# A change to a kernel

A Trainium2 kernel in raw Bass. Each change is traced through the code before it is run; then its result is given, and at the end why.

## The inputs

From the reference program:

~~~python
kernel_name = 'mk_hybrid_d1_jaxref_r4_0f58e4'
~~~

The reference program's inputs, by name, type and shape:

~~~text
L0_attn_a_x: float32 [32, 512, 256]
L0_attn_a_ln1_g: float32 [256]
L0_attn_a_ln1_b: float32 [256]
L0_attn_a_w_qkv: float32 [256, 768]
L0_attn_a_b_qkv: float32 [768]
L0_attn_a_w_out: float32 [256, 256]
L0_attn_a_b_out: float32 [256]
L0_attn_a_ln2_g: float32 [256]
L0_attn_a_ln2_b: float32 [256]
L0_attn_a_w1: float32 [256, 1024]
L0_attn_a_b1: float32 [1024]
L0_attn_a_w2: float32 [1024, 256]
L0_attn_a_b2: float32 [256]
L0_attn_b_Wq: float32 [256, 256]
L0_attn_b_bq: float32 [256]
L0_attn_b_Wk: float32 [256, 256]
L0_attn_b_bk: float32 [256]
L0_attn_b_Wv: float32 [256, 256]
L0_attn_b_bv: float32 [256]
L0_attn_b_Wo: float32 [256, 256]
L0_attn_b_bo: float32 [256]
L0_ffn_expert_embeddings: float32 [8, 256]
L0_ffn_first_linear: float32 [8, 512, 256]
L0_ffn_second_linear: float32 [8, 256, 512]
~~~

## The kernel

This version passes the check below. Parts that the changes do not touch are left out, as marked.

~~~python
from contextlib import ExitStack
import concourse.bass as bass
from concourse import mybir
F32 = mybir.dt.float32
F32R = mybir.dt.float32r
BF16 = mybir.dt.bfloat16
U32 = mybir.dt.uint32
ACT = mybir.ActivationFunctionType
ALU = mybir.AluOpType
AX = mybir.AxisListType
P = 128
NB, T, C = 32, 512, 256
TT = T // P
CT = C // P
NH, HD = 16, 16
NPAIR = NH // 2
# ... lines 17 to 19 left out
KPAD = BUCKET + T
NE, TOPK, EI = 8, 2, 512
# ... lines 22 to 30 left out
        for name, bank in jobs:
# ... lines 32 to 37 left out
        bank, k = self.of[job]
# ... lines 39 to 41 left out
class Chain:
    def __init__(self, sem, engine, per, passed):
        self.sem, self.engine, self.per, self.passed, self.n, self.i = sem, engine, per, passed, 0, 0
    def start(self, i):
        self.i, self.n = i, 0
    def link(self, ins):
        self.n += 1
        assert self.n <= self.per, "more links than per"
        ins.then_inc(self.sem, 1)
        self.engine.wait_ge(self.sem, self.i * self.per + self.n)
    def end(self):
        assert self.n == self.per, f"links: {self.n}, per: {self.per}"
def apart(engine, passed):
    engine.sem_inc(passed, 1)
# ... lines 56 to 68 left out
def stack(sp, QS, KS, kcol, parts, bounce, S, i):
# ... lines 70 to 75 left out
    for blk, (q, k) in enumerate((("q_hi", "k_hi"), ("q_hi", "k_lo"), ("q_lo", "k_hi"))):
        for e in range(2):
            to = 3 * HD * e + HD * blk
            by_head = {n: bounce[n[0]][n.endswith("lo") * 1].rearrange("(a e d) n -> e d a n", e=2, d=HD)[e] for n in (q, k)}
            sp.dma_start(QS[to:to + HD, e::2, :].bitcast(F32), by_head[q]).then_inc(S["stacked"], 16)
            sp.dma_start(KS[to:to + HD, :, kcol:kcol + T].bitcast(F32), by_head[k]).then_inc(S["stacked"], 16)
def statistics(nc, chain, src, st, mv, ready):
    for t in range(TT):
        ins = nc.vector.bn_stats(st[:, t, :], src[:, t, :])
    chain.link(ins)
    apart(chain.engine, chain.passed)
# ... lines 87 to 92 stand in the diff
    for t in range(TT):
        ins = engine.tensor_scalar(dst[:, t, :], src[:, t, :], mv[:, t, 0:1], rs[:, t:t + 1],
                                      ALU.subtract, ALU.mult)
    return ins
def transposes(nc, dst, src, c, ident):
    for t in range(TT):
        ins = nc.tensor.transpose(dst[:, t * P:(t + 1) * P], src[:, t, c * P:(c + 1) * P], ident[:])
# ... lines 100 to 105 left out
    b["idx"] = sb("idx", [P, TOPK * TT], U32)
    return b
TOP_LINKS, WEIGHT_LINKS, RANK_LINKS = 11, 5, 2 + 8 + 3
# ... lines 109 to 111 left out
def take_logits(nc, dve, b, J, bank, full, free, n):
    k = J.bank("logit")
    dve.wait_ge(full[k], J.turn(n, "logit"))
    nc.vector.tensor_copy(b["lg"][:], bank[k][:, 0:TT * NE].rearrange("p (t e) -> p t e", e=NE)).then_inc(free[k], 1)
    dve.wait_ge(free[k], J.drained(n, "logit"))
def route_top(nc, link, b, w, k):
    V = nc.vector
    src, eq, o, m, pm = (b["lg2"] if k else b["lg"]), b["eq"], b["o"], b["m"], b["pm"]
# ... lines 120 to 126 left out
def route_gap(nc, b, S):
    nc.vector.tensor_tensor(b["gap"][:], b["m"][:, 1, :], b["m"][:, 0, :], ALU.subtract).then_inc(S["gap_ready"], 1)
def route_weights(nc, dve, link, b, S, i):
    V = nc.vector
# ... lines 131 to 139 left out
def route_ranks(nc, dve, link, b, w, J, bank, full, free, n, S, i, tab, part=None):
    V = nc.vector
    o, p, rank, slot, r, s, kept, prod = (b[k] for k in ("o", "p", "rank", "slot", "r", "s", "kept", "prod"))
    cum = J.bank("cum")
    if part in (None, 0):
        dve.wait_ge(full[cum], J.turn(n, "cum"))
        link(V.tensor_tensor(rank[:], bank[cum][:, 0:TT * NE].rearrange("p (t e) -> p t e", e=NE),
                             b["carry"][:].unsqueeze(1).broadcast_to([P, TT, NE]), ALU.add))
        V.tensor_tensor(b["carry"][:], bank[cum][:, TT * NE:TT * NE + NE], b["carry"][:], ALU.add).then_inc(free[cum], 1)
        link(V.tensor_tensor(slot[:], rank[:], w["base"][:], ALU.add))
    for k in range(TOPK):
        if part in (None, k + 1):
            for what, dst in ((rank, r), (slot, s)):
                link(V.tensor_tensor(prod[:], o[:, k, :, :], what[:], ALU.mult))
                link(V.tensor_reduce(dst[:, k, :], prod[:], AX.X, ALU.add))
    if part in (None, 2):
        link(V.tensor_scalar(kept[:], r[:], 1.0, None, ALU.is_ge))
        link(V.scalar_tensor_tensor(kept[:], r[:], float(CAP), kept[:], ALU.is_le, ALU.mult))
        link(V.tensor_scalar(r[:], kept[:], -BIG, BIG, ALU.mult, ALU.add))
        V.tensor_tensor(tab["w"][:, bass.ds(i * TOPK * TT, TOPK * TT)].rearrange("p (k t) -> p k t", t=TT),
                        p[:], kept[:], ALU.mult)
        V.tensor_tensor(b["idx"][:].rearrange("p (k t) -> p k t", t=TT), s[:], r[:], ALU.add).then_inc(S["idx_ready"], 1)
# ... lines 162 to 168 left out
def count_picks(nc, pe, b, w, J, bank, full, free, S, i, turn=None):
# ... lines 170 to 178 left out
def logits(nc, pe, zT, wr, J, bank, full, free, i, passed=None):
# ... lines 180 to 192 left out
    nc.gpsimd.tensor_copy(tab["idx"][:, bass.ds(i * TOPK * TT, TOPK * TT)], b["idx"][:])
# ... lines 194 to 205 left out
        ins = nc.tensor.matmul(bank[n][0:width, 0:C], VT[:, c, lo:lo + width], wv[:, c, :], start=c == 0, stop=c == CT - 1)
# ... lines 207 to 211 left out
        ins = nc.tensor.matmul(bank[n][:], w[:, c, m * P:(m + 1) * P], XT[:, c, lo:lo + T], start=c == 0, stop=c == CT - 1)
# ... lines 213 to 252 left out
def semaphore(nc, used, name):
    used.append(nc.alloc_semaphore(name))
# ... lines 255 to 259 left out
def sems(nc, used, prefix, names):
    return {n: semaphore(nc, used, f"{prefix}_{n}") for n in names.split()}
# ... lines 262 to 265 left out
    for dst, src in loads:
# ... lines 267 to 283 left out
def after(engine, sem, value):
    if not isinstance(value, int) or value > 0:
        engine.wait_ge(sem, value)
def stack_half(sp, QS, KS, half, bounce, sem, kcol=0):
    by_head = {k: v.rearrange("s (f a e d) n -> s f e d a n", f=2, e=2, d=HD) for k, v in bounce.items()}
    for blk, (q, k) in enumerate(((0, 0), (0, 1), (1, 0))):
        for e in range(2):
            to = 3 * HD * e + HD * blk
            sp.dma_start(QS[to:to + HD, 8 * half + e:8 * half + 8:2, :].bitcast(F32), by_head["q"][q, half, e]).then_inc(sem, 16)
            sp.dma_start(KS[to:to + HD, 4 * half:4 * half + 4, kcol:kcol + T].bitcast(F32), by_head["k"][k, half, e]).then_inc(sem, 16)
HALF_DMAS = 12
NKT, QW = 5, 3 * BUCKET
def queries_of(kt):
    q0, q1 = max(0, P * kt - BUCKET), min(T, P * kt + 2 * BUCKET)
# ... lines 298 to 308 stand in the diff
    on_banks += [(("f1", m), 7) for m in range(FT)] + [(("f2", q), 5 + q) for q in range(2)]
    JM = Turns(on_banks)
    AT = {job: u for u, job, _ in MISC}
    JS = Turns([(("s", k), 2 + k % 2) for k in range(TT * NPAIR)])
    JA = Turns([(("st", u), u % 2) for u in range(STEPS)])
# ... lines 314 to 318 left out
    def sb(name, shape, dt=F32):
        return ctx.enter_context(nc.sbuf_tensor("l_" + name, shape, dt))
    bank, full, free = banks(nc, ctx, used, "l")
# ... lines 322 to 332 left out
    st = {k: sb("st" + k, [P, TT, 6]) for k in "FOC"}
    mv = {k: sb("mv" + k, [P, TT, 2]) for k in "FOC"}
# ... lines 335 to 337 left out
    hT = sb("hT", [P, CT, KPAD])
    parts = [sb(f"parts{n}", [P, 2, T], F32R) for n in range(2)]
    QS, KS = ([sb(f"{n}{p}", [P, heads, width], F32R) for p in range(2)] for n, heads, width in
              (("QS", NH, T), ("KS", NPAIR, KPAD)))
    VP = [sb(f"VP{p}", [P, NKT, NH, 2 * HD]) for p in range(2)]
    nm, mT = sb("nm", [P, TT, NH]), sb("mT", [NH // 2, T], F32R)
# ... lines 344 to 346 left out
    nT = sb("nT", [P, CT, T])
    y, res, z = sb("y", [P, TT, C]), sb("res", [P, TT, C]), sb("z", [P, TT, C])
    G = [parts[m // 2][:, m % 2, :].bitcast(F32) for m in range(4)]
# ... lines 350 to 356 stand in the diff
    bounce, bounced = d["bounce"], [S["bounced0"], S["bounced1"]]
    stacked, m_in = [S["stacked0"], S["stacked1"]], [S["m_in0"], S["m_in1"]]
# ... lines 359 to 372 left out
    block = ctx.enter_context(nc.Block())
    @block.sync
# ... lines 375 to 381 stand in the diff
        def row_of_maxima(f, buf, s):
            sp.dma_start(QS[buf][STACK:STACK + 1, 8 * f:8 * f + 8, :].bitcast(F32), mT[:, :].bitcast(F32)).then_inc(m_in[f], 16)
# ... lines 384 to 386 left out
        def bounce_part(n, m):
            drained(n, ("qk", m))
            sp.dma_start(bounce["qk"[m // 2]][:, (m % 2) * P:(m % 2 + 1) * P, :].rearrange("s p n -> p s n"),
                         parts[m % 2][:].bitcast(F32)).then_inc(bounced[m % 2], 16)
        def period(i, p, on_now):
            n = i + 2
            if "C" in on_now:
                for q in range(2):
                    drained(n - 1, ("f2", q))
                sp.dma_start(rows(d["x1"], i - 2), res[:]).then_inc(S["x1_out"], 16)
# ... lines 397 to 400 left out
            if "A" in on_now:
                drained(n, ("mT", 1))
                row_of_maxima(1, p, i)
            if "F" in on_now:
                sp.wait_ge(S["t0_ready"], i + 3)
                apart(sp, S["sp_passed"])
                sp.dma_start(rows(d["x2"], i + 2), x[:]).then_inc(S["t0_out"], 16)
            if "O" in on_now:
                if isinstance(i, int) and i == 1:
                    sp.wait_ge(S["cleared"], CLEARED)
# ... lines 411 to 417 left out
                sp.dma_start(res[:], rows(a["x"], i - 1)).then_inc(S["x_again"], 16)
            if "F" in on_now:
                if not isinstance(i, int) or i + 3 < NB:
                    sp.wait_ge(S["hh_ready"], i + 3)
# ... lines 422 to 424 left out
                    sp.dma_start(x[:], rows(a["x"], i + 3)).then_inc(S["x_in"], 16)
# ... lines 426 to 435 left out
            if "S" in on_now:
                drained(n, ("mT", 0))
# ... lines 438 to 441 left out
        sp.wait_ge(S["cleared"], CLEARED)
        for k in range(2):
            sp.wait_ge(bounced[k], 32 * NB)
    @block.gpsimd
# ... lines 446 to 451 stand in the diff
        chain_f = Chain(S["poolF_own"], pool, 5, S["pool_passed"])
        chain_r = Chain(S["poolR_own"], pool, 1, S["pool_passed"])
        chain_o = Chain(S["poolO_own"], pool, 1, S["pool_passed"])
        chain_c = Chain(S["poolC_own"], pool, 1, S["pool_passed"])
        pool.wait_ge(S["weights"], LOADED)
        def everywhere(bias):
            return bias[:].unsqueeze(1).broadcast_to([P, TT, C])
        def period(i, p, on_now):
# ... lines 460 to 462 left out
            if "F" in on_now:
                chain_f.start(i + 2)
                pool.wait_ge(S["statsF"], i + 3)
# ... lines 466 to 473 left out
                V.tensor_tensor(r[:, 1, :], u[:, 1, :], half[:], ALU.pow).then_inc(S["rstdF"], 1)
# ... lines 475 to 491 left out
    def _(act):
        A = nc.scalar
        act.wait_ge(S["weights"], LOADED)
        act.wait_ge(S["consts"], 1)
        def copy(n, job, dst, height=P, func=ACT.Copy, **more):
# ... lines 497 to 499 left out
        def period(i, p, on_now):
            n = i + 2
            for u in range(STEPS + FT + 1):
                slot, e = u // 2, u % 2
                if "A" in on_now and u < STEPS:
# ... lines 505 to 508 left out
                    act.wait_ge(full[e], JA.turn(i, ("st", u)))
# ... lines 510 to 526 left out
                for m in range(4):
                    if u == AT["qk", m] and "F" in on_now:
                        k = JM.bank(("qk", m))
                        after(act, bounced[m % 2], 16 * (2 * (i + 2) + m // 2))
                        act.wait_ge(full[k], JM.turn(n, ("qk", m)))
                        A.activation(parts[m % 2][:, 0, :], bank[k][:], ACT.Identity, bias=bqk[:, m:m + 1]).then_inc(S["hi_ready"], 1)
                if u in (12, 21, 31, 41) and "A" in on_now:
                    g = u // 10 - 1
                    if g == 0:
# ... lines 536 to 542 stand in the diff
                    m = u - STEPS
                    if m < 2 and "F" in on_now:
                        act.wait_ge(bounced[m], 32 * (i + 3))
                    copy(n, ("f1", m), G[m % 4], func=ACT.Gelu, bias=bf1[:, m:m + 1])
        periods(act, period)
    @block.vector
    def _(dve):
        V = nc.vector
# ... lines 551 to 561 stand in the diff
        dve.wait_ge(S["zeroed"], 2)
        for p in range(2):
            V.memset(VP[p][:, :, :, HD:HD + 1], 1.0)
        dve.wait_ge(S["weights"], LOADED)
# ... lines 566 to 570 left out
        V.tensor_scalar(bqk[:, 0:CT], bqk[:, 0:CT], HD ** -0.5, None, ALU.mult).then_inc(S["consts"], 1)
        dve.wait_ge(S["consts"], 1)
        def add_bias(i, p, q):
# ... lines 574 to 576 left out
            tiles = [t for t in (2 * q, 2 * q + 1) if t < NKT]
# ... lines 578 to 582 left out
        def period(i, p, on_now):
            n = i + 2
            for u in range(STEPS + FT + 1):
                for k in max_jobs(u) if "S" in on_now else ():
                    if k == 0 and "A" in on_now:
                        dve.wait_ge(full[JM.bank(("mT", 0))], JM.turn(n - 1, ("mT", 0)))
                    if k == 16 and "A" in on_now:
                        dve.wait_ge(full[JM.bank(("mT", 1))], JM.turn(n, ("mT", 1)))
# ... lines 591 to 594 left out
                for q in range(3):
                    if u == AT["v", q] and "S" in on_now:
                        add_bias(i, 1 - p, q)
                if "F" in on_now:
                    if u == 1:
# ... lines 600 to 609 stand in the diff
                        for t in range(TT):
                            ins = V.tensor_scalar(hh[:, t, :], x[:, t, :], rs["F"][:, 1, t:t + 1], None, ALU.mult)
                        ins.then_inc(S["hh_ready"], 1)
                    for m in range(4):
                        if u == AT["qk", m]:
                            at = JM.bank(("qk", m))
                            dve.wait_ge(S["hi_ready"], 4 * (i + 2) + m + 1)
                            V.scalar_tensor_tensor(parts[m % 2][:, 1, :], bank[at][:], bqk[:, m:m + 1],
                                                   parts[m % 2][:, 0, :].bitcast(F32), ALU.add, ALU.subtract).then_inc(free[at], 1)
                if "O" in on_now:
# ... lines 620 to 639 left out
                    if u == 24:
                        dve.wait_ge(S["rstdO"], i)
                        normalize(nc, y, h2, mv["O"], rs["O"][:, 0, :]).then_inc(S["h2_ready"], 1)
                    if u == STEPS + FT:
                        dve.wait_ge(S["res_ready"], i)
                        for q in range(2):
                            at = JM.bank(("f2", q))
                            dve.wait_ge(full[at], JM.turn(n, ("f2", q)))
                            V.tensor_tensor(res[:, 2 * q:2 * q + 2, :], bank[at][:].rearrange("p (t n) -> p t n", t=2),
                                            res[:, 2 * q:2 * q + 2, :], ALU.add).then_inc(free[at], 1)
                            dve.wait_ge(free[at], JM.drained(n, ("f2", q)))
                if "C" in on_now:
# ... lines 652 to 658 stand in the diff
                        normalize(nc, res, z, mv["C"], rs["C"][:, 0, :]).then_inc(S["z_ready"], 1)
                    if u == AT["logit"]:
                        take_logits(nc, dve, b, JM, bank, full, free, n)
                    if u in (AT["logit"], AT["logit"] + 1):
                        route_top(nc, chain_c.link, b, w, u - AT["logit"])
                    if u == AT["logit"] + 2:
                        route_gap(nc, b, S)
                    if u == AT["logit"] + 4:
                        route_weights(nc, dve, chain_c.link, b, S, i - 2)
                    if AT["cum"] <= u < AT["cum"] + 3:
                        route_ranks(nc, dve, chain_c.link, b, w, JM, bank, full, free, n, S, i - 2, tab, u - AT["cum"])
            if isinstance(i, int) and i == 1:
                dve.wait_ge(S["cleared"], CLEARED)
        periods(dve, period)
    @block.tensor
    def _(pe):
        M = nc.tensor
        open_banks(pe, free)
        pe.wait_ge(S["weights"], LOADED)
        pe.wait_ge(S["consts"], 1)
# ... lines 679 to 682 left out
        def scores(i, p, u):
# ... lines 684 to 686 left out
            pe.wait_ge(free[e], JA.turn(i, ("st", u)))
# ... lines 688 to 813 left out
def phase_experts(nc, ctx, used, a, d, prefix):
# ... lines 815 to 822 left out
    def sb(name, shape, dt=F32):
        return ctx.enter_context(nc.sbuf_tensor(prefix + name, shape, dt))
    bank, full, free = banks(nc, ctx, used, prefix)
# ... lines 826 to 832 left out
    S = sems(nc, used, prefix, "ident x_in0 x_in1 w_in w_hi w_lo x_hi h_hi y_out0 y_out1 sp_passed pe_passed")
    x_in, y_out = ([S[n + str(p)] for p in range(2)] for n in ("x_in", "y_out"))
# ... lines 835 to 915 left out
        V = nc.vector
# ... lines 917 to 981 left out
def fetch_rows(nc, pool, got, idx, d, S, tab, i, p, link):
    link(nc.gpsimd.tensor_copy(idx[p][:], tab["idx"][:, bass.ds(i * TOPK * TT, TOPK * TT)]))
    apart(pool, S["pool_passed"])
    for n in range(TOPK * TT):
        pool.indirect_dma_start(got[p][:, n, :], None, d["done"], bass.IndirectOffsetOnAxis(ap=idx[p][:, n:n + 1], axis=0),
                                bounds_check=NE * CAP - 1, oob_is_err=False).then_inc(S[f"got{p}"], 16)
def combine(nc, link, x, got, wt, tab, i):
    link(nc.vector.tensor_copy(wt[:], tab["w"][:, bass.ds(i * TOPK * TT, TOPK * TT)]))
    for k in range(TOPK):
        for t in range(TT):
            n = k * TT + t
            ins = nc.vector.scalar_tensor_tensor(x[:, t, :], got[:, n, :], wt[:, n:n + 1], x[:, t, :], ALU.mult, ALU.add)
        if k == 0:
            link(ins)
# ... lines 996 to 1006 stand in the diff
    JA = Turns([(("st", n), n % 2) for n in range(2 * UNITS)])
    JO = Turns([(("o", g), 5) for g in range(NG)])
    def sb(name, shape, dt=F32):
        return ctx.enter_context(nc.sbuf_tensor("b_" + name, shape, dt))
    bank, full, free = banks(nc, ctx, used, "b")
# ... lines 1012 to 1019 left out
    got = [sb(f"got{p}", [P, TOPK * TT, C]) for p in range(2)]
    idx = [sb(f"idx{p}", [P, TOPK * TT], U32) for p in range(2)]
    wt, t0, tT = sb("wt", [P, TOPK * TT]), sb("t0", [P, TT, C]), sb("tT", [P, CT, T])
    st = {k: sb("st" + k, [P, TT, 6]) for k in "FO"}
    mv = {k: sb("mv" + k, [P, TT, 2]) for k in "FO"}
# ... lines 1025 to 1027 left out
    QS, KS = ([sb(f"{n}{p}", [P, heads, T], F32R) for p in range(2)] for n, heads in (("QS", NH), ("KS", NPAIR)))
    VP = [sb(f"VP{p}", [P, TT, NH, 2 * HD]) for p in range(2)]
    nm, mT = sb("nm", [P, TT, NH]), [sb(f"mT{f}", [NH // 2, T], F32R) for f in range(2)]
    pr, oT = sb("pr", [P, 2, HG, T]), sb("oT", [P, NG, T])
    sums, on, nT = sb("sums", [P, TT, NH]), sb("on", [P, TT, C]), sb("nT", [P, CT, T])
# ... lines 1033 to 1039 stand in the diff
    bounce, bounced = d["bounce"], [S["bounced0"], S["bounced1"]]
    stacked, m_in, got_in = [S["stacked0"], S["stacked1"]], [S["m_in0"], S["m_in1"]], [S["got0"], S["got1"]]
    def mat(m):
# ... lines 1043 to 1053 left out
    def m_row(sp, f, buf, s):
        sp.dma_start(QS[buf][ROWS:ROWS + 1, 8 * f:8 * f + 8, :].bitcast(F32), mT[f][:, :].bitcast(F32)).then_inc(m_in[f], 16)
    @block.sync
    def _(sp):
        load_all(sp, S["weights"], loads)
        sp.dma_start(x[:], rows(d["x1"], 0)).then_inc(S["x_in"], 16)
        sp.wait_ge(S["casts"], 64)
        def period(i, p, on_now):
            n = i + 2
            if "O" in on_now:
# ... lines 1064 to 1067 left out
                sp.dma_start(res[:], rows(d["x2"], i - 1)).then_inc(S["res_in"], 16)
# ... lines 1069 to 1086 left out
            if "F" in on_now:
                after(sp, stacked[1], 16 * HALF_DMAS * (i + 2))
                apart(sp, S["sp_passed"])
                for m in range(4):
                    sp.wait_ge(free[JM.bank(("qk", m))], JM.drained(n, ("qk", m)))
# ... lines 1092 to 1100 left out
            if "S" in on_now:
                sp.wait_ge(free[JM.bank(("mT", 0))], JM.drained(n, ("mT", 0)))
                apart(sp, S["sp_passed"])
                m_row(sp, 0, 1 - p, i + 1)
            if "O" in on_now:
# ... lines 1106 to 1108 left out
                sp.dma_start(rows(d["x3"], i - 1), res[:]).then_inc(S["x3_out"], 16)
# ... lines 1110 to 1113 left out
            sp.wait_ge(bounced[k], 32 * NB)
    @block.gpsimd
# ... lines 1116 to 1130 stand in the diff
                chain_f.start(i + 2)
                root(nc, pool, chain_f.link, mv["F"], rs["F"], rt["F"], half, S["statsF"], i + 3, S["rstdF"], S["pool_passed"])
                pool.wait_ge(S["rstdF"], i + 3)
                apart(pool, S["pool_passed"])
                normalize_on(V, x, t0, mv["F"], rs["F"][:, 0, :]).then_inc(S["t0_ready"], 1)
            if "C" in on_now:
                issue_rows(nc, pool, z, b, d, S, i - 2, tab)
            if "F" in on_now and (not isinstance(i, int) or i + 3 < NB):
                fetch.start(i + 3)
                fetch_rows(nc, pool, got, idx, d, S, tab, i + 3, 1 - p, fetch.link)
            if "O" in on_now:
                pool.wait_ge(S["res_in"], 16 * i)
                apart(pool, S["pool_passed"])
                V.tensor_tensor(res[:], res[:], bo[:].unsqueeze(1).broadcast_to([P, TT, C]), ALU.add).then_inc(S["res_ready"], 1)
            if "C" in on_now:
                pool.wait_ge(S["sent"], 16 * TOPK * TT * (i - 1))
            if "O" in on_now:
                chain_o.start(i - 1)
                root(nc, pool, chain_o.link, mv["O"], rs["O"], rt["O"], half, S["statsO"], i, S["rstdO"], S["pool_passed"])
                pool.wait_ge(S["rstdO"], i)
                apart(pool, S["pool_passed"])
                normalize_on(V, res, z, mv["O"], rs["O"][:, 0, :]).then_inc(S["z_ready"], 1)
        periods(pool, period)
    @block.scalar
    def _(act):
        A = nc.scalar
        act.wait_ge(S["weights"], LOADED)
        act.wait_ge(S["consts"], 1)
        def copy(n, job, dst, height=P):
            k = JM.bank(job)
            act.wait_ge(full[k], JM.turn(n, job))
            A.activation(dst, bank[k][0:height, :], ACT.Copy).then_inc(free[k], 1)
        def copy_group(s, g):
            act.wait_ge(S["pv_done"], TT * (NG * s + g + 1))
            A.activation(oT[:, g, :], outputs[:], ACT.Copy).then_inc(free[5], 1)
        def period(i, p, on_now):
            n = i + 2
            for u in range(UNITS):
                slot = u // 2
                if "A" in on_now:
                    if u % 2 == 0:
                        after(act, S["pv_done"], NG * TT * i + slot - 1)
                    for s in range(2):
                        k = JA.bank(("st", 2 * u + s))
                        act.wait_ge(full[k], JA.turn(i, ("st", 2 * u + s)))
                        A.activation(pr[:, slot % 2, 2 * (u % 2) + s, :], bank[k][:], ACT.Exp).then_inc(free[k], 1)
                if u == AT["mT", 1] and "A" in on_now:
                    after(act, m_in[1], 16 * i)
                    copy(n, ("mT", 1), mT[1][:, :], NH // 2)
                if u == 1 and "O" in on_now:
                    copy_group(i - 1, NG - 1)
                for c in range(CT):
                    if u == AT["tT", c] and "F" in on_now:
                        copy(n, ("tT", c), tT[:, c, :])
                    if u == AT["nT", c] and "O" in on_now:
# ... lines 1186 to 1193 stand in the diff
                    if u == AT["qk", m] and "F" in on_now:
                        after(act, bounced[m % 2], 16 * (2 * (i + 2) + m // 2))
                        act.wait_ge(full[JM.bank(("qk", m))], JM.turn(n, ("qk", m)))
                        A.activation(parts[m % 2][:, 0, :], bank[JM.bank(("qk", m))][:], ACT.Identity, bias=bqk[:, m:m + 1]).then_inc(S["hi_ready"], 1)
# ... lines 1198 to 1221 stand in the diff
        V.tensor_copy(w["tri"][:], trif)
# ... lines 1223 to 1230 stand in the diff
        def period(i, p, on_now):
            n = i + 2
            for u in range(UNITS):
                if "S" in on_now:
                    h = u // 2
                    if u == 0 and "A" in on_now:
                        dve.wait_ge(full[JM.bank(("mT", 0))], JM.turn(n - 1, ("mT", 0)))
                    if u == UNITS // 2 and "A" in on_now:
                        dve.wait_ge(full[JM.bank(("mT", 1))], JM.turn(n, ("mT", 1)))
# ... lines 1240 to 1243 left out
                if "F" in on_now:
                    if u == 0:
                        chain_f.start(i + 2)
# ... lines 1247 to 1258 stand in the diff
                            at = JM.bank(("qk", m))
                            V.scalar_tensor_tensor(parts[m % 2][:, 1, :], bank[at][:], bqk[:, m:m + 1], parts[m % 2][:, 0, :].bitcast(F32),
                                                   ALU.add, ALU.subtract).then_inc(free[at], 1)
                for q in range(2):
                    if u == AT["v", q] and "S" in on_now:
                        after(dve, S["pv_done"], NG * TT * i)
                        dve.wait_ge(full[JM.bank(("v", q))], JM.turn(n, ("v", q)))
                        at = JM.bank(("v", q))
                        V.tensor_tensor(VP[1 - p][:, 2 * q:2 * q + 2, :, 0:HD], bank[at][:].rearrange("p (t h d) -> p t h d", t=2, d=HD),
# ... lines 1268 to 1278 stand in the diff
                    for t in range(TT):
                        if u == AT["n", t]:
# ... lines 1281 to 1287 left out
                    for q in range(2):
                        if u == AT["y", q]:
                            dve.wait_ge(S["res_ready"], i)
                            dve.wait_ge(full[JM.bank(("y", q))], JM.turn(n, ("y", q)))
                            at = JM.bank(("y", q))
# ... lines 1293 to 1306 stand in the diff
    def _(pe):
        M = nc.tensor
        open_banks(pe, free)
        pe.wait_ge(S["weights"], LOADED)
        pe.wait_ge(S["consts"], 1)
        def products(i, p, slot):
            g, kt = slot // TT, slot % TT
            if slot == NG * TT - 1:
                for n in (4 * slot + 2, 4 * slot + 3):
                    pe.wait_ge(free[JA.bank(("st", n))], JA.drained(i, ("st", n)))
# ... lines 1317 to 1326 left out
        def extra(i, p, job):
# ... lines 1328 to 1346 left out
            elif kind == "qk":
                if k == 0:
                    drained(n, ("tT", 0), ("tT", 1))
# ... lines 1350 to 1359 left out
            elif kind == "y":
                if k == 0:
                    drained(n, ("nT", 0), ("nT", 1))
                for t in (2 * k, 2 * k + 1):
                    for c in range(CT):
                        ins = M.matmul(to[:, (t % 2) * C:(t % 2 + 1) * C], nT[:, c, t * P:(t + 1) * P], wo[:, c, :],
                                       start=c == 0, stop=c == CT - 1)
            elif kind == "zT":
                pe.wait_ge(S["z_ready"], i)
                ins = transposes(nc, to, z, k, ident)
            else:
                drained(n, ("zT", 0), ("zT", 1))
                logits(nc, pe, nT, wr, JM, bank, full, free, n, S["pe_passed"])
            if kind not in ("cum", "logit"):
                ins.then_inc(full[JM.bank(job)], 1)
        def period(i, p, on_now):
            n = i + 2
            todo = {u: (job, stage) for u, job, stage in MISC}
            for u in range(UNITS):
                g, kt, e = u // 8, u % 8 // 2, u % 2
                if "A" in on_now:
                    if u % 16 == 0:
                        pe.wait_ge(m_in[u // 16], 16 * (i + 1))
                        if u == 16:
                            pe.wait_ge(stacked[1], 16 * HALF_DMAS * (i + 1))
                    for s in range(2):
                        k = JA.bank(("st", 2 * u + s))
                        pe.wait_ge(free[k], JA.turn(i, ("st", 2 * u + s)))
                        M.matmul(bank[k][:], KS[p][0:ROWS + 1, 2 * g + e, kt * P:(kt + 1) * P],
                                 QS[p][0:ROWS + 1, HG * g + 2 * e + s, :], start=True, stop=True).then_inc(full[k], 1)
                if u % 2 == 1:
                    if u > 1 and "A" in on_now:
                        products(i, p, u // 2 - 1)
                    if u == 1 and "O" in on_now:
                        products(i - 1, 1 - p, NG * TT - 1)
                if "S" in on_now:
# ... lines 1396 to 1398 left out
                    for t in (2 * e, 2 * e + 1):
                        k = JS.bank(("s", 4 * h + t))
                        pe.wait_ge(free[k], JS.turn(i + 1, ("s", 4 * h + t)))
                        M.matmul(bank[k][:], QS[1 - p][0:ROWS, h, t * P:(t + 1) * P], KS[1 - p][0:ROWS, h // 2, :],
                                 start=True, stop=True).then_inc(full[k], 1)
                if u in todo:
                    job, stage = todo[u]
                    if stage not in on_now or job not in ("cum", "logit"):
                        pe.wait_ge(free[JM.bank(job)], JM.turn(n, job))
                        apart(pe, S["pe_passed"])
                    if stage in on_now:
                        extra(i, p, job)
# ... lines 1411 to 1414 left out
def phase_combine(nc, ctx, used, a, d, tab, out):
    def sb(name, shape, dt=F32):
        return ctx.enter_context(nc.sbuf_tensor("c_" + name, shape, dt))
    x = [sb(f"x{p}", [P, TT, C]) for p in range(2)]
    got = [sb(f"got{p}", [P, TOPK * TT, C]) for p in range(2)]
    idx = [sb(f"idx{p}", [P, TOPK * TT], U32) for p in range(2)]
    wt = sb("wt", [P, TOPK * TT])
    S = sems(nc, used, "c", "zeroed x_in0 x_in1 first got0 got1 sum_ready out0 out1 dve_own pool_own dve_passed pool_passed pe_passed sp_passed")
    x_in, left = [S["x_in0"], S["x_in1"]], [S["out0"], S["out1"]]
    block = ctx.enter_context(nc.Block())
    @block.sync
    def _(sp):
        for p in range(2):
            sp.dma_start(x[p][:], rows(d["x3"], p)).then_inc(x_in[p], 16)
        def sequence(i, j, p, last):
# ... lines 1430 to 1432 left out
            if not last:
                sp.wait_ge(left[p], 16 * j + 16)
                apart(sp, S["sp_passed"])
                sp.dma_start(x[p][:], rows(d["x3"], i + 2)).then_inc(x_in[p], 16)
# ... lines 1437 to 1444 left out
    def _(pool):
        pool.wait_ge(S["zeroed"], 1)
        chain = Chain(S["pool_own"], pool, 1, S["pool_passed"])
# ... lines 1448 to 1462 left out
    def _(dve):
# ... lines 1464 to 1466 left out
        chain = Chain(S["dve_own"], dve, 2, S["dve_passed"])
# ... lines 1468 to 1478 left out
def program(nc, a, out):
    d = {n: nc.dram_tensor(f"d_{n}", (NB * T, C), F32).ap() for n in ("x1", "x2", "x3", "queue", "done")}
    d["bounce"] = {n: nc.dram_tensor(f"d_{n}_parts", (2, C, T), F32).ap() for n in "qk"}
    with ExitStack() as ctx:
        tab = {"idx": ctx.enter_context(nc.sbuf_tensor("tab_idx", [P, NB * TOPK * TT], U32)),
               "w": ctx.enter_context(nc.sbuf_tensor("tab_w", [P, NB * TOPK * TT], F32))}
        for phase, *more in ((phase_local, tab), (phase_experts, "e1_"), (phase_alibi, tab), (phase_experts, "e2_"),
                             (phase_combine, tab, out)):
            with ExitStack() as own:
                used = []
# ... lines 1489 to 1557 left out
~~~

## The check

Each version is built for the chip and then run in the instruction-level simulator with its race detector on. The run must end, and the outputs must be finite and agree with the reference within bounds. A version can fail by a data race, a semaphore race, a deadlock, NaN or inf, wrong values, a read of memory that it has not written, or a refusal by the build. The simulator fills memory that was never written with NaN and refuses most reads of bytes that still belong to an earlier tile. The race detector takes semaphore waits and drains, with what follows from them, as order. Queue order serves between TensorE's matmuls and transposes, except in the row-tile case below; on another engine it does not order a compute instruction's write after an earlier compute instruction's read, whatever the distance. It also counts as data races, when nothing orders them, two engines on one PSUM bank and 32-partition quadrant, reads included; two matmuls from different row tiles of one tiling mode into one bank and quadrant; and two Pool instructions in which different Q7 cores both read or both write the same 16 partitions, the cores being counted from each operand's start partition. A wait on an engine's compute instruction covers its earlier compute instructions. Most reads of SBUF or PSUM bytes last written under another tensor's name are refused, padding included.

## Change 1, to the kernel above

~~~diff
--- before.py
+++ after.py
@@ -87,6 +87,15 @@
     for t in range(TT):
         ins = nc.vector.bn_aggr(mv[:, t, :], st[:, t, :])
     ins.then_inc(ready, 1)
+def some_statistics(nc, chain, src, st, mv, ready, f):
+    for t in (2 * f, 2 * f + 1):
+        ins = nc.vector.bn_stats(st[:, t, :], src[:, t, :])
+    chain.link(ins)
+    apart(chain.engine, chain.passed)
+    for t in (2 * f, 2 * f + 1):
+        ins = nc.vector.bn_aggr(mv[:, t, :], st[:, t, :])
+    if f == 1:
+        ins.then_inc(ready, 1)
 def normalize(nc, src, dst, mv, rs):
     return normalize_on(nc.vector, src, dst, mv, rs)
 def normalize_on(engine, src, dst, mv, rs):
@@ -298,11 +307,11 @@
     return q0, q1, q0 - (P * kt - BUCKET)
 def phase_local(nc, ctx, used, a, d, tab):
     STEPS = 2 * NG * NKT
-    MISC = [(0, ("v", 0), "S"), (1, ("mT", 1), "A"), (2, ("v", 1), "S"), (3, ("v", 2), "S"), (5, ("zT", 0), "C"),
-            (6, ("zT", 1), "C"), (7, ("hT", 0), "F"), (8, ("hT", 1), "F"), (9, ("n", 0), "O"), (10, ("n", 1), "O"),
-            (11, ("n", 2), "O"), (12, ("n", 3), "O"), (13, "logit", "C"), (14, ("nT", 0), "O"), (15, ("nT", 1), "O"),
-            (16, ("qk", 0), "F"), (17, ("y", 0), "O"), (18, ("qk", 1), "F"), (19, ("y", 1), "O"), (20, "cum", "C"),
-            (21, ("qk", 2), "F"), (24, ("qk", 3), "F"), (28, ("h2T", 0), "O"), (30, ("h2T", 1), "O"), (38, ("mT", 0), "S")]
+    MISC = [(0, ("v", 0), "S"), (1, ("mT", 1), "A"), (2, ("v", 1), "S"), (3, ("v", 2), "S"), (6, ("zT", 0), "C"),
+            (7, ("zT", 1), "C"), (8, ("hT", 0), "F"), (9, ("hT", 1), "F"), (10, ("n", 0), "O"), (11, ("n", 1), "O"),
+            (12, ("n", 2), "O"), (12, ("n", 3), "O"), (14, "logit", "C"), (15, ("nT", 0), "O"), (16, ("nT", 1), "O"),
+            (17, ("qk", 0), "F"), (18, ("y", 0), "O"), (19, ("qk", 1), "F"), (20, ("y", 1), "O"), (21, "cum", "C"),
+            (22, ("qk", 2), "F"), (24, ("qk", 3), "F"), (29, ("h2T", 0), "O"), (31, ("h2T", 1), "O"), (38, ("mT", 0), "S")]
     on_banks = [(job, (7, 5, 6)[n % 3]) for n, (_, job, _) in enumerate(MISC)]
     MISC += [(STEPS + m, ("f1", m), "O") for m in range(FT)]
     MISC += [(STEPS + 1, ("f2", q), "O") for q in range(2)]
@@ -350,7 +359,7 @@
     b = route_tiles(sb)
     zero = z
     masks, trif = y[:, 0:2, 0:QW], y[:, 2, 0:P]
-    S = sems(nc, used, "l", """weights zeroed cleared consts casts x_in statsF statsO statsC rstdF rstdO rstdC t0_ready hh_ready
+    S = sems(nc, used, "l", """weights zeroed zero_ready cleared consts casts x_in statsF statsO statsC rstdF rstdO rstdC t0_ready hh_ready
         hi_ready bounced0 bounced1 stacked0 stacked1 m_in0 m_in1 pv_done sums_own t0_out y_in yb_ready h2_ready x_again
         res_ready x1_out z_ready gap_ready gap_exp picks_ready idx_ready sent f_own o_own c_own poolF_own poolR_own
         poolO_own poolC_own dve_passed pool_passed pe_passed sp_passed act_passed""")
@@ -375,7 +384,7 @@
     def _(sp):
         sp.dma_start(x[:], rows(a["x"], 0)).then_inc(S["x_in"], 16)
         load_all(sp, S["weights"], loads)
-        sp.wait_ge(S["zeroed"], 1)
+        sp.wait_ge(S["zero_ready"], 1)
         for t in range(NE * CAP // T):
             sp.dma_start(queue[t], zero[:]).then_inc(S["cleared"], 16)
         sp.wait_ge(S["casts"], 32)
@@ -446,6 +455,9 @@
     def _(pool):
         V = nc.gpsimd
         V.memset(half[:], -0.5)
+        V.memset(QS[1][:].bitcast(F32), 0.0)
+        V.memset(KS[1][:].bitcast(F32), 0.0)
+        V.memset(VP[1][:], 0.0).then_inc(S["zeroed"], 1)
         pool.wait_ge(S["zeroed"], 2)
         for p in range(2):
             pool.dma_start(KS[p][STACK:STACK + 1, :, :], a["c_one"]).then_inc(S["casts"], 16)
@@ -536,7 +548,7 @@
                         act.wait_ge(full[JM.bank(("n", 3))], JM.turn(n, ("n", 3)))
                     act.wait_ge(S["pv_done"], NKT * (NG * i + g + 1))
                     A.activation(oT[:, g, :], outputs[:], ACT.Copy).then_inc(free[4], 1)
-                if u == 16 and "C" in on_now:
+                if u == 17 and "C" in on_now:
                     act.wait_ge(S["gap_ready"], i - 1)
                     A.activation(b["e2"][:], b["gap"][:], ACT.Exp).then_inc(S["gap_exp"], 1)
                 if STEPS <= u < STEPS + FT and "O" in on_now:
@@ -551,11 +563,10 @@
         chain_f = Chain(S["f_own"], dve, 1, S["dve_passed"])
         chain_o = Chain(S["o_own"], dve, 1, S["dve_passed"])
         chain_c = Chain(S["c_own"], dve, 1 + ROUTER_LINKS, S["dve_passed"])
-        V.memset(zero[:], 0.0).then_inc(S["zeroed"], 1)
-        for p in range(2):
-            V.memset(QS[p][:].bitcast(F32), 0.0)
-            V.memset(KS[p][:].bitcast(F32), 0.0)
-            V.memset(VP[p][:], 0.0)
+        V.memset(zero[:], 0.0).then_inc(S["zero_ready"], 1)
+        V.memset(QS[0][:].bitcast(F32), 0.0)
+        V.memset(KS[0][:].bitcast(F32), 0.0)
+        V.memset(VP[0][:], 0.0)
         V.memset(hT[:, :, 0:BUCKET], 0.0)
         V.memset(b["carry"][:], 0.0)
         V.memset(w["ones"][:], 1.0).then_inc(S["zeroed"], 1)
@@ -600,10 +611,10 @@
                         chain_f.start(i + 2)
                         dve.wait_ge(S["x_in"], 16 * (i + 3))
                         statistics(nc, chain_f, x, st["F"], mv["F"], S["statsF"])
-                    if u == 4:
+                    if u == 5:
                         dve.wait_ge(S["rstdF"], i + 3)
                         normalize(nc, x, x, mv["F"], rs["F"][:, 0, :]).then_inc(S["t0_ready"], 1)
-                    if u == 5:
+                    if u == 6:
                         dve.wait_ge(S["t0_ready"], i + 3)
                         for c in range(CT):
                             after(dve, full[JM.bank(("h2T", c))], JM.turn(n - 1, ("h2T", c)))
@@ -652,7 +663,7 @@
                     if u == 0:
                         chain_c.start(i - 2)
                         statistics(nc, chain_c, res, st["C"], mv["C"], S["statsC"])
-                    if u == 3:
+                    if u == 4:
                         dve.wait_ge(S["rstdC"], i - 1)
                         if not isinstance(i, int) or i > 2:
                             dve.wait_ge(S["sent"], 16 * TOPK * TT * (i - 2))
@@ -996,11 +1007,11 @@
     return ins
 def phase_alibi(nc, ctx, used, a, d, tab):
     ROWS = STACK + 6
-    MISC = [(2, ("v", 0), "S"), (3, ("v", 1), "S"), (4, "cum", "C"), (5, ("n", 0), "O"), (6, ("n", 1), "O"), (7, ("tT", 0), "F"),
-            (8, ("n", 2), "O"), (9, ("tT", 1), "F"), (10, ("n", 3), "O"), (11, ("mT", 1), "A"), (12, ("qk", 0), "F"),
-            (13, ("nT", 0), "O"), (14, ("qk", 1), "F"), (15, ("nT", 1), "O"), (16, ("qk", 2), "F"), (17, ("y", 0), "O"),
-            (18, ("qk", 3), "F"), (19, ("y", 1), "O"), (20, ("mT", 0), "S"), (26, ("zT", 0), "O"), (27, ("zT", 1), "O"),
-            (29, "logit", "O")]
+    MISC = [(2, ("v", 0), "S"), (3, ("v", 1), "S"), (5, ("n", 0), "O"), (6, "cum", "C"), (6, ("n", 1), "O"), (7, ("n", 2), "O"),
+            (8, ("n", 3), "O"), (9, ("mT", 1), "A"), (10, ("tT", 0), "F"), (11, ("tT", 1), "F"), (12, ("nT", 0), "O"),
+            (13, ("nT", 1), "O"), (14, ("qk", 0), "F"), (15, ("y", 0), "O"), (16, ("qk", 1), "F"), (17, ("y", 1), "O"),
+            (18, ("qk", 2), "F"), (20, ("mT", 0), "S"), (22, ("qk", 3), "F"), (26, ("zT", 0), "O"), (27, ("zT", 1), "O"),
+            (30, "logit", "O")]
     AT = {job: u for u, job, _ in MISC}
     JM = Turns([(job, 6 + n % 2) for n, (_, job, _) in enumerate(MISC)])
     JS = Turns([(("s", n), 2 + n % 3) for n in range(2 * UNITS)])
@@ -1033,7 +1044,7 @@
     res, z = sb("res", [P, TT, C]), sb("z", [P, TT, C])
     b = route_tiles(sb)
     trif = z[:, 0, 0:P]
-    S = sems(nc, used, "b", """weights zeroed casts consts x_in got0 got1 combined statsF statsO rstdF rstdO t0_ready hi_ready
+    S = sems(nc, used, "b", """weights zeroed got_zeroed casts consts x_in got0 got1 combined statsF statsO rstdF rstdO t0_ready hi_ready
         bounced0 bounced1 stacked0 stacked1 m_in0 m_in1 pv_done sums_own on_ready x2_out res_in res_ready x3_out z_ready
         gap_ready gap_exp picks_ready idx_ready sent fetch_own f_own o_own c_own poolF_own poolO_own
         dve_passed pool_passed pe_passed sp_passed act_passed""")
@@ -1116,15 +1127,19 @@
     def _(pool):
         V = nc.gpsimd
         V.memset(half[:], -0.5)
-        pool.wait_ge(S["zeroed"], 1)
+        fetch = Chain(S["fetch_own"], pool, 1, S["pool_passed"])
+        fetch.start(0)
+        pool.wait_ge(S["got_zeroed"], 2)
+        fetch_rows(nc, pool, got, idx, d, S, tab, 0, 0, fetch.link)
+        V.memset(QS[1][:].bitcast(F32), 0.0)
+        V.memset(KS[1][:].bitcast(F32), 0.0)
+        V.memset(VP[1][:], 0.0).then_inc(S["zeroed"], 1)
+        pool.wait_ge(S["zeroed"], 2)
         for p in range(2):
             pool.dma_start(KS[p][STACK:ROWS + 1, :, :], a["c_alibi_k"]).then_inc(S["casts"], 16)
             pool.dma_start(QS[p][STACK:ROWS, :, :], a["c_alibi_q"]).then_inc(S["casts"], 16)
-        fetch = Chain(S["fetch_own"], pool, 1, S["pool_passed"])
         chain_f = Chain(S["poolF_own"], pool, 1, S["pool_passed"])
         chain_o = Chain(S["poolO_own"], pool, 1, S["pool_passed"])
-        fetch.start(0)
-        fetch_rows(nc, pool, got, idx, d, S, tab, 0, 0, fetch.link)
         pool.wait_ge(S["weights"], LOADED)
         def period(i, p, on_now):
             if "F" in on_now:
@@ -1186,8 +1201,8 @@
                         copy(n, ("nT", c), nT[:, c, :])
                     if u == AT["zT", c] and "O" in on_now:
                         copy(n, ("zT", c), nT[:, c, :])
-                if u in (10, 17, 25) and "A" in on_now:
-                    if u == 10:
+                if u in (9, 17, 25) and "A" in on_now:
+                    if u == 9:
                         after(act, full[JM.bank(("n", 3))], JM.turn(n, ("n", 3)))
                     copy_group(i, u // 8 - 1)
                 for m in range(4):
@@ -1198,24 +1213,24 @@
                 if u == AT["mT", 0] and "S" in on_now:
                     after(act, m_in[0], 16 * (i + 1))
                     copy(n, ("mT", 0), mT[0][:, :], NH // 2)
-                if u == 0 and "C" in on_now:
+                if u == 2 and "C" in on_now:
                     act.wait_ge(S["gap_ready"], i - 1)
                     A.activation(b["e2"][:], b["gap"][:], ACT.Exp).then_inc(S["gap_exp"], 1)
         periods(act, period)
     @block.vector
     def _(dve):
         V = nc.vector
-        chain_f = Chain(S["f_own"], dve, 3, S["dve_passed"])
-        chain_o = Chain(S["o_own"], dve, 1 + TOP_LINKS, S["dve_passed"])
+        chain_f = Chain(S["f_own"], dve, 6, S["dve_passed"])
+        chain_o = Chain(S["o_own"], dve, 2 + TOP_LINKS, S["dve_passed"])
         chain_c = Chain(S["c_own"], dve, WEIGHT_LINKS + RANK_LINKS, S["dve_passed"])
         for p in range(2):
-            V.memset(QS[p][:].bitcast(F32), 0.0)
-            V.memset(KS[p][:].bitcast(F32), 0.0)
-            V.memset(got[p][:], 0.0)
-            V.memset(VP[p][:], 0.0)
+            V.memset(got[p][:], 0.0).then_inc(S["got_zeroed"], 1)
+        V.memset(QS[0][:].bitcast(F32), 0.0)
+        V.memset(KS[0][:].bitcast(F32), 0.0)
+        V.memset(VP[0][:], 0.0)
         V.memset(b["carry"][:], 0.0)
         V.memset(w["ones"][:], 1.0).then_inc(S["zeroed"], 1)
-        dve.wait_ge(S["zeroed"], 1)
+        dve.wait_ge(S["zeroed"], 2)
         for p in range(2):
             V.memset(VP[p][:, :, :, HD:HD + 1], 1.0)
         dve.wait_ge(S["weights"], LOADED)
@@ -1223,8 +1238,8 @@
         V.tensor_scalar(wqk[:, :, 0:C], wqk[:, :, 0:C], HD ** -0.5, None, ALU.mult)
         V.tensor_scalar(bqk[:, 0:CT], bqk[:, 0:CT], HD ** -0.5, None, ALU.mult).then_inc(S["consts"], 1)
         dve.wait_ge(S["consts"], 1)
-        def add_pick(f, k, buf):
-            for t in range(TT):
+        def add_pick(k, buf, tiles):
+            for t in tiles:
                 ins = V.scalar_tensor_tensor(x[:, t, :], got[buf][:, k * TT + t, :], wt[:, k * TT + t:k * TT + t + 1], x[:, t, :],
                                              ALU.mult, ALU.add)
             return ins
@@ -1247,12 +1262,15 @@
                         dve.wait_ge(S["x_in"], 16 * (i + 3))
                         dve.wait_ge(got_in[p], 8 * TOPK * TT * (i - p + 4))
                         chain_f.link(V.tensor_copy(wt[:], tab["w"][:, bass.ds((i + 2) * TOPK * TT, TOPK * TT)]))
-                        chain_f.link(add_pick(i + 2, 0, p))
-                    if u == 1:
-                        add_pick(i + 2, 1, p).then_inc(S["combined"], 1)
-                        dve.wait_ge(S["combined"], i + 3)
-                    if u == 3:
-                        statistics(nc, chain_f, x, st["F"], mv["F"], S["statsF"])
+                    if u < 4:
+                        ins = add_pick(u // 2, p, (u % 2 * 2, u % 2 * 2 + 1))
+                        if u < 3:
+                            chain_f.link(ins)
+                        else:
+                            ins.then_inc(S["combined"], 1)
+                            dve.wait_ge(S["combined"], i + 3)
+                    if u in (4, 5):
+                        some_statistics(nc, chain_f, x, st["F"], mv["F"], S["statsF"], u - 4)
                     for m in range(4):
                         if u == AT["qk", m]:
                             dve.wait_ge(S["hi_ready"], 4 * (i + 2) + m + 1)
@@ -1268,11 +1286,13 @@
                                         bv[:].rearrange("p (h d) -> p h d", d=HD).unsqueeze(1).broadcast_to([P, 2, NH, HD]),
                                         ALU.add).then_inc(free[at], 1)
                 if "C" in on_now:
-                    if u == 2:
+                    if u == 0:
+                        route_gap(nc, b, S)
+                    if u == 3:
                         chain_c.start(i - 2)
                         route_weights(nc, dve, chain_c.link, b, S, i - 2)
-                    if u in (5, 6, 7):
-                        route_ranks(nc, dve, chain_c.link, b, w, JM, bank, full, free, n, S, i - 2, tab, u - 5)
+                    if u in (6, 7, 8):
+                        route_ranks(nc, dve, chain_c.link, b, w, JM, bank, full, free, n, S, i - 2, tab, u - 6)
                 if "O" in on_now:
                     if u == 0:
                         chain_o.start(i - 1)
@@ -1293,14 +1313,13 @@
                             V.tensor_tensor(res[:, 2 * q:2 * q + 2, :], bank[at][:].rearrange("p (t n) -> p t n", t=2),
                                             res[:, 2 * q:2 * q + 2, :], ALU.add).then_inc(free[at], 1)
                             dve.wait_ge(free[JM.bank(("y", q))], JM.drained(n, ("y", q)))
-                    if u == 20:
-                        statistics(nc, chain_o, res, st["O"], mv["O"], S["statsO"])
+                    if u in (AT["y", 1] + 1, AT["y", 1] + 2):
+                        some_statistics(nc, chain_o, res, st["O"], mv["O"], S["statsO"], u - AT["y", 1] - 1)
                     if u == AT["logit"]:
                         take_logits(nc, dve, b, JM, bank, full, free, n)
                         route_top(nc, chain_o.link, b, w, 0)
                     if u == AT["logit"] + 1:
                         route_top(nc, chain_o.link, b, w, 1)
-                    if u == AT["logit"] + 2:
                         route_gap(nc, b, S)
         periods(dve, period)
     @block.tensor
~~~

### Trace

1. The diff in order.
 - `some_statistics`: bn_stats and bn_aggr on half the tiles, one link per call, `ready` incremented only for `f == 1`.
 - Local `MISC`: later units. `("n", 2)` and `("n", 3)` both sit at 12, and bank assignment stays by index.
 - Local semaphore list: `zero_ready` added. SP waits on it before the queue-clearing DMAs.
 - Local Pool and DVE memsets: QS/KS/VP buffer 1 moves to Pool, which also increments `zeroed`.
 - Local units: ACT gap exp 16 to 17, DVE normalize 4 to 5, `hh` 5 to 6, C-normalize 3 to 4.
 - Alibi `MISC`: new order and units. `"cum"` and `("n", 1)` are both at 6, and banks 6/7 alternate by index.
 - Alibi semaphore list and Pool prologue: `got_zeroed` added, first `fetch_rows` moved up, buffer 1 memsets on Pool.
 - Alibi ACT: `copy_group` 10 to 9, gap exp u 0 to 2.
 - Alibi DVE: chains of 6 and 2 + TOP_LINKS, memsets split, `add_pick` in halves over u 0 to 3, statistics at u 4 and 5, weights at 3, ranks at 6 to 8, `route_gap` at C u 0.
 - Alibi O tail: split statistics after `("y", 1)`. The condition `AT["logit"] + 2` is removed and its `route_gap` stays.

2. Local zeroing. Could someone read buffer 1 before Pool fills it? `V.memset(VP[1][:], 0.0).then_inc(S["zeroed"], 1)` gives one count and DVE's `w["ones"]` memset gives the other. Both engines wait for 2 before the `casts` DMAs and the `VP[p][:, :, :, HD:HD + 1]` memsets. A wait on an engine's compute instruction covers its earlier compute instructions, here all memsets, so all buffers are filled. SP needs only `zero`, and `zero_ready` is on exactly that memset. Closed.

3. Local `MISC` with two jobs at u 12. Does the PE loop hold more than one job per unit? Its lines are left out. However, the unchanged additions put `("f1", 1)`, `("f2", 0)` and `("f2", 1)` all at `STEPS + 1`, so that phase already schedules three jobs at one unit. Banks: index 11 (`n`,2) gives 11 % 3 = 2, bank 6; index 12 gives bank 7. They differ. No fault is shown here.

4. Local shifts. `AT["logit"]` is 14, so the gap comes at 16, ACT exp at 17 and weights at 18, keeping the order producer, exp, consumer. z is written at DVE u 4 and zT runs at 6; t0/hh comes at 5 and 6 and hT at 8. Each is behind its own semaphore. Closed.

5. Alibi prologue. `got_zeroed` is raised once per `got` buffer and Pool waits for 2 before `fetch_rows(..., 0, 0, ...)`, so no gather lands before the zeroing. `chain` per is 1, with one link for `fetch.start(0)`. QS[0]/KS[0]/VP[0] on DVE and the buffer 1 memsets on Pool meet at `zeroed` 2. Closed.

6. Alibi chain counts. F: the `wt` link, `add_pick` links at u 0, 1, 2, then two statistics links, which makes 6 = the declared 6. O: two statistics links plus TOP_LINKS. `add_pick` at u 2 and 3 (k = 1) follows linked k = 0 picks on the same tiles. `combined` is waited for before `bn_stats` at u 4. Closed.

7. Alibi PE loop: does one unit hold two jobs here? The printed lines are `todo = {u: (job, stage) for u, job, stage in MISC}` and `if u in todo:` / `job, stage = todo[u]`. A dict keeps one value per key, and the last one wins. The entries `(6, "cum", "C"), (6, ("n", 1), "O")` share key 6, so `todo[6]` is `(("n", 1), "O")` and `"cum"` is never visited. The old list had `(4, "cum", "C")` with every unit distinct.

8. What does the lost visit cost? `JM = Turns([(job, 6 + n % 2) for n, (_, job, _) in enumerate(MISC)])` still counts it. Indices: v0 0, v1 1, n0 2, cum 3, n1 4, n2 5, n3 6, mT1 7, tT0 8, tT1 9. Odd indices use bank 7, so its sequence is v1, cum, n2, mT1, tT1, nT1, y0, y1, mT0, zT0, logit: 11 turns per period, of which PE now serves 10.

9. First trip, i = -2, n = 0. At u 3 PE handles v1 on bank 7. At u 6 it handles n1 on bank 6. At u 7 it reaches n2: its stage O is off, so the branch runs `pe.wait_ge(free[JM.bank(job)], JM.turn(n, job))`, whose count lets v1 and cum pass first. A release for cum comes only from visiting it: the skip path for an inactive stage, or the DVE drain `then_inc(free[cum], 1)` when C is on. Neither occurs, since DVE runs `route_ranks` only for `"C" in on_now`, and at i = -2 C is off. Could a left-out line supply it? The skip lines 1411 to 1414 lie after the `todo` lookup and the printed branch is keyed to its job. The body of `Turns` is also left out, but its use as a per-bank turn number is fixed by every wait.

10. Could PE pass in spite of that? If `free[7]` were one too high at some point, later turns would absorb it. Nothing printed adds an extra release. Middle trip, i = 5: DVE at u 6 executes `dve.wait_ge(full[cum], J.turn(n, "cum"))` for a matmul PE never issues. Even if earlier waits passed, the count on bank 7 would fall one short per period, and the PE waits on bank 7 could not be met. Last trip: the same shortfall persists. The engines wait on each other for ever.

11. Alibi `route_gap`, the other doubtful place. It is now called at O u 31 (`AT["logit"] + 1`) and again at C u 0 of the next period, so `gap_ready` rises twice per item while ACT waits only for `i - 1`. At i = 2 the count 1 is met by the u 31 call, so ACT's Exp may read `gap` while DVE rewrites it at u 0. The PE chain up to ACT's u 2 passes through DVE's u 0 reductions, which precede that rewrite, so the printed waits do not order the two. That is a likely data race, but it needs i = 2, behind the stall at i = -2.

12. Weighing. The double gap call could only be met from period 2 of the alibi phase. The lost `"cum"` key stops TensorE on bank 7 in that phase's first period, on every schedule. The local and expert phases before it show no fault in the printed lines. The forecast is a run that never ends, with PE waiting on `free[7]` for the turn of `("n", 2)`.

Verdict before the run: it deadlocks (chance of passing: 3 in 100).

### Result

The version deadlocked.

~~~text
DeadlockException: Deadlock detected!
simulate(): machine quiescent with 15 timeline(s) still parked — deadlock:
  Core 0: ACT waits for PE, PE waits for ACT.
  The program has branches, so an instruction said to be still to come may never run.
  Core 0: ACT is stuck at I-15857 (Activation, kernel.py:1177): b_full6 (Sem106) is 3 and must be >= 5. PE I-20383 (EventSemaphore) would add 
~~~

## Trying a fix

Steps 7 to 9 found it: `b_full6` is 3 after v0, n0 and n1, with TensorE likely held at n2; ACT needs 5, the turn of `("tT", 0)`. Unit 4 is vacant for `"cum"`. Step 11's doubled `route_gap` is mended too, keeping the added C call.

~~~diff
--- before.py
+++ after.py
@@ -1008,5 +1008,5 @@
 def phase_alibi(nc, ctx, used, a, d, tab):
     ROWS = STACK + 6
-    MISC = [(2, ("v", 0), "S"), (3, ("v", 1), "S"), (5, ("n", 0), "O"), (6, "cum", "C"), (6, ("n", 1), "O"), (7, ("n", 2), "O"),
+    MISC = [(2, ("v", 0), "S"), (3, ("v", 1), "S"), (5, ("n", 0), "O"), (4, "cum", "C"), (6, ("n", 1), "O"), (7, ("n", 2), "O"),
             (8, ("n", 3), "O"), (9, ("mT", 1), "A"), (10, ("tT", 0), "F"), (11, ("tT", 1), "F"), (12, ("nT", 0), "O"),
             (13, ("nT", 1), "O"), (14, ("qk", 0), "F"), (15, ("y", 0), "O"), (16, ("qk", 1), "F"), (17, ("y", 1), "O"),
@@ -1321,5 +1321,4 @@
                     if u == AT["logit"] + 1:
                         route_top(nc, chain_o.link, b, w, 1)
-                        route_gap(nc, b, S)
         periods(dve, period)
     @block.tensor
~~~

Every alibi unit now holds at most one job, so bank 7 gets its turn for `"cum"` between v1 and n2. The weights at unit 3 precede it and the ranks at 6 follow. One gap per item matches ACT's `i - 1`. List order stays, so banks do not move. The risks are a left-out wait in `count_picks` and a hidden race among the moved units; both look smaller than the faults removed. Chance of passing: 77 in 100.

The patched version passed the check.

The run confirms that the patched version ends with sound outputs in the simulator; it was not run on a chip. The patch cures the lost visit and adds no wait. It gives up the change's unit 6 for `"cum"`, one unit after the weights instead of three. `todo` still drops a job wherever two share a unit, so it is another place to mend. No run tested the `route_gap` hunk alone, and the hold at n2 leaned on left-out lines.

## Why change 1 failed

The rule comes from the code: every job in the alibi `MISC` has a turn on its bank, so TensorE must visit each one, active or skipped. Before the change every alibi unit was distinct, so the dict `todo` lost nothing.

A second rule holds for `gap`: one count of `gap_ready` per item, because ACT waits for `i - 1`. A surplus count lets the Exp run beside DVE's rewrite, a likely race.

On a chip the first fault does harm: the wait is unsatisfiable, which the Trainium skill's page on debugging hangs names as a usual cause of a hang.

The trace in hindsight. The forecast was right. Step 7 decided it, and steps 8 and 9 carried the lost key to bank 7 in the first period. Step 3 is false: "index 11 (`n`,2) gives 11 % 3 = 2, bank 6; index 12 gives bank 7". In the local list `("n", 2)` is index 10, bank 5, and `("n", 3)` is index 11, bank 6; they still differ. Steps 3 and 9 leaned on left-out lines, the local TensorE loop, the skip path and `Turns`; the result agrees with the reading of the turns in step 9. The doubled `route_gap` of step 11 was not run to its effect. The patched version lacks it, since the call at `AT["logit"] + 1` is removed.

To carry over. When a reschedule puts two jobs on one unit, check whether the loop that issues them looks them up in a dict keyed by unit, because the dropped job keeps its turn in the bank counts.
